# A change to a kernel

A Trainium2 kernel in Tile. Each change is traced through the code before it is run; then its result is given, and at the end why.

## The inputs

From the reference program:

~~~python
kernel_name = 'mk_gnn_resnorm_d1_gnn_r8_23a17b'
~~~

The reference program's inputs, by name, type and shape:

~~~text
x: float32 [12500, 160]
src: int32 [400000]
dst: int32 [400000]
edge_attr_4: float32 [400000, 4]
edge_attr_64: float32 [400000, 64]
node_vec1: float32 [12500, 1]
L0_gnn_lin1_ws: float32 [64, 64]
L0_gnn_lin1_wv: float32 [32, 32]
L0_gnn_fc_w1: float32 [64, 64]
L0_gnn_fc_w2: float32 [64, 224]
L0_gnn_sc_ws: float32 [64, 96]
L0_gnn_sc_wv: float32 [32, 32]
L0_gnn_lin2_ws: float32 [96, 96]
L0_gnn_lin2_wv: float32 [128, 32]
~~~

## The kernel

This version passes the check below.

~~~python
import math
from contextlib import ExitStack
import concourse.bass as bass
import concourse.tile as tile
from concourse import mybir
from concourse.bass import ds
from concourse.masks import make_identity
from concourse._compat import with_exitstack
F32 = mybir.dt.float32
I32 = mybir.dt.int32
I16 = mybir.dt.int16
BF16 = mybir.dt.bfloat16
U8 = mybir.dt.uint8
AF = mybir.ActivationFunctionType
OP = mybir.AluOpType
AX = mybir.AxisListType
ENG = mybir.EngineType
PSUM = bass.MemoryType.PSUM
P = 128
S = 64
V = 32
V3 = 3 * V
D = S + V3
TB = 5
BG = 25
EG = BG * TB * P
BT = 3
EB = BT * P
W = 16
Q = 4
KB = 4
SIDE = KB * BT
CT = 2 * SIDE
AHEAD = 3 * CT
NF = 4
OWN = 900
BATCH = 16
TURNS = "A"
SLOTS = (2,2,2,2)
EARLY = 4
LEAD = 8
MARGIN = 128
LATE = 7
NO = 16
NWT = 224
NPR = 2 * S + 3 * V3
ROWS = 4 * W
CYC = [(i, (i + 1) % 3, (i + 2) % 3) for i in range(3)]
PIECE = {k: n for n, k in enumerate(
    ("w2a", "w2b", "D0", "D1", "D2", "C0", "C1", "C2", "w1a", "w1b", "B0", "B1", "B2"))}
@with_exitstack
def gnn_kernel(
    ctx: ExitStack,
    tc: tile.TileContext,
    x,
    xs_t,
    xv_t,
    attr,
    src,
    dst,
    dst_b,
    ea,
    es_t,
    lin1_ws,
    lin1_wv,
    fc_w1,
    fc_w2,
    sc_ws,
    sc_wv,
    lin2_ws,
    lin2_wv,
    out,
):
    nc = tc.nc
    N = x.shape[0]
    NT = attr.shape[1]
    NP = NT * P
    G = src.shape[0]
    GT = src.shape[2]
    TT = G * GT
    NB = -(-TT // BT)
    RATE = round(N / NB)
    assert NP >= N - 1 + W
    consts = ctx.enter_context(tc.tile_pool(name="consts", bufs=1))
    dram = ctx.enter_context(tc.tile_pool(name="dram", bufs=1, space=bass.MemoryType.DRAM))
    h_tab = dram.tile([N, D], F32, name="h_tab")
    bounds = dram.tile([1, NB], I32, name="bounds")
    of_tile = dram.tile([1, NB * BT], I32, name="of_tile")
    least = dram.tile([1, 1], I32, name="least")
    in_order = ctx.enter_context(ExitStack())
    in_order.enter_context(tc.manual_schedule(
        engines={ENG.PE, ENG.DVE, ENG.Activation, ENG.Pool, ENG.SP}))
    rel = consts.tile([P, TT], I16, name="rel")
    rows = consts.tile([1, NB], I32, name="rows")
    early = consts.tile([1, 1], F32, name="early")
    zero = consts.tile([P, 1], F32, name="zero")
    nc.vector.memset(zero, 0.0)
    ones = consts.tile([1, P], F32, name="ones")
    nc.vector.memset(ones, 1.0)
    again = consts.tile([1, 1], I32, name="again")
    redo = consts.tile([1, 1], I32, name="redo")
    loads = ctx.enter_context(tc.tile_pool(name="loads", bufs=2))
    ends = ctx.enter_context(ExitStack())
    ends_pool = ends.enter_context(tc.tile_pool(name="ends", bufs=1))
    def quads(halves):
        out = []
        for t in range(0, max(halves), 2):
            out.append([(half, u) for half in range(2) for u in range(t, t + 2) if u < halves[half]])
        return out
    chunks = [(c, (SIDE, SIDE)) for c in range(0, TT - CT + 1, CT)]
    left = len(chunks) * CT
    if left < TT:
        assert BT <= TT - left < 2 * BT
        chunks.append((left, (BT, TT - left - BT)))
    def tile_of(c, half, u):
        t0, halves = chunks[c]
        return t0 + half * halves[0] + u
    steps = []
    for c, (_, halves) in enumerate(chunks):
        for i, slots in enumerate(quads(halves)):
            steps.append((c, i, [(tile_of(c, half, u), half, u) for half, u in slots]))
    slot_of = {}
    for _, _, tiles in steps:
        for t, _, _ in tiles:
            slot_of[t] = len(slot_of)
    aheads = {}
    def ahead(t):
        a0 = t // AHEAD * AHEAD
        if a0 not in aheads:
            n = min(AHEAD, TT - a0)
            idx = loads.tile([P, AHEAD], I32, name="idx")
            eat = loads.tile([P, AHEAD, 4], F32, name="eat")
            k = 0
            while k < n:
                g, u = divmod(a0 + k, GT)
                m = min(n - k, GT - u)
                nc.sync.dma_start(idx[:, k:k + m], src[g][:, u:u + m])
                nc.sync.dma_start(eat[:, k:k + m].rearrange("p t k -> p (t k)"),
                                  ea[g].rearrange("p t k -> p (t k)")[:, 4 * u:4 * (u + m)])
                k += m
            aheads[a0] = a0, idx, eat
        return aheads[a0]
    def index(t):
        a0, idx, _ = ahead(t)
        return idx[:, t - a0:t - a0 + 1]
    def by_slots(out, of, n, f):
        m = n // CT
        for u in range(SIDE if m else 0):
            at = u // 2 * 4 + u % 2
            o, i = out[:, at:at + 1], of[:, u:u + 1]
            f(bass.AP(tensor=o.tensor, offset=o.offset,
                      ap=[o.ap[0], [CT * o.ap[1][0], m], [2 * o.ap[1][0], 2], *o.ap[2:]]),
              bass.AP(tensor=i.tensor, offset=i.offset,
                      ap=[i.ap[0], [CT * i.ap[1][0], m], [SIDE * i.ap[1][0], 2], *i.ap[2:]]),
              u // BT, m)
        return m * CT
    def blocks_of(j):
        c, k = divmod(j, KB)
        n = -(-chunks[c][1][0] // BT)
        return 2 * KB * c + k, 2 * KB * c + n + k
    def in_pairs(a):
        return a.rearrange("o (c k h) -> o h c k", k=KB, h=2)
    ess = {}
    def load_chunk(c, queue=nc.sync):
        if c in ess:
            return
        t0, halves = chunks[c]
        es = ess[c] = loads.tile([2 * S, SIDE * P], F32, name="es")
        for half, n in enumerate(halves):
            to = es[half * S:(half + 1) * S]
            e0 = (t0 + half * halves[0]) * P
            queue.dma_start(to[:, :n * P], es_t[:, e0:e0 + n * P])
    ident = consts.tile([P, P], F32, name="ident")
    make_identity(nc, ident)
    iota_i = consts.tile([P, W], I32, name="iota_i")
    nc.gpsimd.iota(iota_i, pattern=[[1, W]], base=0, channel_multiplier=0)
    eps = consts.tile([P, 1], F32, name="eps")
    nc.vector.memset(eps, 1e-5)
    w1 = consts.tile([2 * S, 2 * S], F32, name="w1")
    nc.vector.memset(w1, 0.0)
    w2 = consts.tile([2 * S, NWT], F32, name="w2")
    l2 = consts.tile([P, 11, V3], F32, name="l2")
    nc.vector.memset(l2, 0.0)
    share = ends_pool.tile([1, NB], I32, name="share")
    even = NB // (2 * KB) * 2 * KB
    U = 4
    dt = ends_pool.tile([P, TT], I32, name="dt")
    base_f = ends_pool.tile([1, NB], F32, name="base_f")
    assert N % 4 == 0
    QN = N // 4
    CH = U * P
    starts = list(range(0, QN, CH))
    starts = starts[-1:] + starts[:-1]
    with tc.tile_pool(name="nodes", bufs=len(starts)) as nodes, tc.tile_pool(
        name="nodes_ps", bufs=6, space=PSUM
    ) as nps, tc.tile_pool(name="z_ps", bufs=2, space=PSUM) as zps:
        loaded = []
        def load(c0):
            cn = min(CH, QN - c0)
            xw = nodes.tile([P, 2, 2, CH], F32, name="xw")
            xz = nodes.tile([P, CH], F32, name="xz")
            for k, m in enumerate((xs_t, xv_t)):
                nc.sync.dma_start(xw[:, k, :, :cn],
                                  bass.AP(tensor=m.tensor, offset=m[0:1, c0:c0 + 1].offset,
                                          ap=[[2 * QN, P], [QN, 2], [1, cn]]))
            z = xv_t[2 * V:2 * V + 1, c0:c0 + 1]
            nc.sync.dma_start(xz[:, :cn], bass.AP(tensor=z.tensor, offset=z.offset,
                                                  ap=[[QN, P], [1, cn]]))
            loaded.append((c0, cn, xw, xz))
        load(starts[0])
        def spread(w, ap):
            return bass.AP(tensor=w.tensor, offset=w.offset, ap=[*ap, [1, w.shape[1]]])
        ws = ends_pool.tile([P, S], F32, name="ws")
        nc.scalar.dma_start(ws, spread(lin1_ws, [[S, S], [0, 2]]))
        wv = ends_pool.tile([P, V], F32, name="wv")
        for i in range(2):
            nc.scalar.dma_start(wv[i * S:(i + 1) * S], spread(lin1_wv, [[V, V], [0, 2]]))
        wz = ends_pool.tile([P, V], F32, name="wz")
        nc.scalar.dma_start(wz, spread(lin1_wv, [[V, V], [0, 4]]))
        NQ = -(-QN // P)
        at_k = ends_pool.tile([P, 4, NQ], F32, name="at_k")
        for q in range(4):
            t0, s = divmod(q * QN, P)
            nc.gpsimd.dma_start(at_k[:P - s, q], attr[s:, t0:t0 + NQ])
            if s:
                m = min(NQ, NT - t0 - 1)
                assert m == NQ or P - s >= QN - (NQ - 1) * P
                nc.gpsimd.dma_start(at_k[P - s:, q, :m], attr[:s, t0 + 1:t0 + 1 + m])
        nc.gpsimd.iota(share[:, :even], pattern=[[2 * KB * RATE, even // (2 * KB)], [RATE, KB], [KB * RATE, 2]],
                       base=0, channel_multiplier=0)
        nc.gpsimd.iota(share[:, even:], pattern=[[RATE, NB - even]], base=even * RATE, channel_multiplier=0)
        for c0 in starts[1:3]:
            load(c0)
        nc.scalar.dma_start(dt[0:1], dst[0:1])
        at = consts.tile([P, NT], F32, name="at")
        nc.scalar.dma_start(at, attr)
        for c0 in starts[3:]:
            load(c0)
        at_q = at_k.rearrange("p q b -> p b q")
        l1s = consts.tile([P, 2, S], F32, name="l1s")
        l1v = consts.tile([P, 2, 2, V], F32, name="l1v")
        l1z = consts.tile([P, 4, V], F32, name="l1z")
        halves = ends_pool.tile([P, 2], F32, name="halves")
        sides = ends_pool.tile([P, 2, 2], F32, name="sides")
        quarter = ends_pool.tile([P, 4], F32, name="quarter")
        nc.vector.tensor_reduce(halves, ident.rearrange("p (r h) -> p h r", h=2), AX.X, OP.add)
        nc.vector.tensor_scalar_mul(halves, halves, 1.0 / math.sqrt(S))
        nc.vector.tensor_mul(l1s, ws[:, None, :].to_broadcast([P, 2, S]),
                             halves[:, :, None].to_broadcast([P, 2, S]))
        nc.vector.tensor_reduce(sides, ident.rearrange("p (i r h) -> p h i r", i=2, h=2), AX.X, OP.add)
        nc.vector.tensor_scalar_mul(sides, sides, 1.0 / math.sqrt(V))
        nc.vector.tensor_mul(l1v, wv[:, None, None, :].to_broadcast([P, 2, 2, V]),
                             sides[:, :, :, None].to_broadcast([P, 2, 2, V]))
        nc.vector.tensor_reduce(quarter, ident.rearrange("p (c q) -> p q c", q=4), AX.X, OP.add)
        nc.vector.tensor_scalar_mul(quarter, quarter, 1.0 / math.sqrt(V))
        nc.vector.tensor_mul(l1z, wz[:, None, :].to_broadcast([P, 4, V]),
                             quarter[:, :, None].to_broadcast([P, 4, V]))
        scales = []
        def scale(most):
            for m, by in scales[:most]:
                nc.vector.tensor_scalar_mul(m, m, by)
            del scales[:most]
        def block_diagonal(name, w, n, scale, queue=nc.scalar):
            k = w.shape[0]
            m = consts.tile([n * k, n * k], F32, name=name)
            nc.vector.memset(m, 0.0)
            for i in range(n):
                queue.dma_start(m[i * k:(i + 1) * k, i * k:(i + 1) * k], w)
            if scale != 1.0:
                scales.append((m, scale))
            return m
        index(0)
        raw = ends_pool.tile([2 * S, NWT], F32, name="raw")
        for half in range(2):
            r = slice(half * S, (half + 1) * S)
            nc.sync.dma_start(w1[r, r], fc_w1)
            nc.sync.dma_start(raw[r], fc_w2)
        def bases():
            firsts = dt[0:1, 0:(even - 1) * BT + 1:BT].rearrange("o (c h k) -> o h c k", k=KB, h=2)
            for half in range(2):
                nc.vector.tensor_copy(in_pairs(rows[:, :even])[:, half], firsts[:, half])
            nc.vector.tensor_copy(rows[:, even:], dt[0:1, even * BT:(NB - 1) * BT + 1:BT])
            nc.vector.tensor_copy(base_f, rows)
            nc.vector.tensor_sub(share, rows, share)
            nc.vector.tensor_reduce(early, share, AX.X, OP.min)
            nc.vector.tensor_scalar(early, early, -float(MARGIN), None, op0=OP.is_lt)
        for c0, cn, xw, xz in loaded:
            if c0 == 3 * CH:
                bases()
            ht = nodes.tile([P, U, 4, D], F32, name="ht", bufs=3)
            pz = zps.tile([P, U, 4, V], F32, name="pz")
            b0 = c0 // P
            nb = -(-cn // P)
            blocks = [slice(u * P, min(cn, (u + 1) * P)) for u in range(nb)]
            n = min(cn, P)
            assert all(c.stop - c.start == n for c in blocks)
            for u, c in enumerate(blocks):
                nc.tensor.matmul(pz[:n, u].rearrange("p q c -> p (q c)"), xz[:, c],
                                 l1z.rearrange("p q c -> p (q c)"), start=True, stop=True)
            nc.vector.tensor_mul(
                ht[:n, :nb, :, P:], pz[:n, :nb],
                at_q[:n, b0:b0 + nb, :, None].to_broadcast([n, nb, 4, V]))
            for u, c in enumerate(blocks):
                ps = nps.tile([P, 2, 2, 2, S], F32, name="hp")
                for s in range(2):
                    for k, m in enumerate((l1s.rearrange("p h c -> p (h c)"),
                                           l1v.rearrange("p h i c -> p (h i c)"))):
                        nc.tensor.matmul(ps[:n, :, s, k], xw[:, k, s, c], m, start=True, stop=True)
                nc.vector.tensor_mul(
                    ht[:n, u, :, :P], ps[:n].rearrange("p h s k c -> p (h s) (k c)"),
                    at_q[:n, b0 + u, :, None].to_broadcast([n, 4, P]))
                to = h_tab.rearrange("(q r) d -> r q d", q=4)[c0 + u * P:c0 + u * P + n]
                if n == P:
                    nc.gpsimd.dma_start(to, ht[:, u])
                else:
                    for q in range(4):
                        nc.gpsimd.dma_start(to[:, q], ht[:n, u, q])
    lo_ps = ends.enter_context(tc.tile_pool(name="lo_ps", bufs=1, space=PSUM))
    lo = lo_ps.tile([P, -(-NB // 512) * 512], F32, name="lo")
    for b0 in range(0, NB, 512):
        b1 = min(NB, b0 + 512)
        nc.tensor.matmul(lo[:, b0:b1], ones, base_f[:, b0:b1], start=True, stop=True)
    load_chunk(0, nc.gpsimd)
    nc.gpsimd.dma_start(dt, dst)
    half_at = consts.tile([P, NT], F32, name="half_at")
    nc.vector.tensor_scalar_mul(half_at, at, 0.5)
    iota = consts.tile([P, W], F32, name="iota")
    nc.vector.tensor_copy(iota, iota_i)
    at_c = 0
    for a, b in ((64, 128), (0, 64), (192, 224), (160, 192), (128, 160)):
        nc.vector.tensor_scalar_mul(w2[:, at_c:at_c + b - a], raw[:, a:b], 1.0 / math.sqrt(64))
        at_c += b - a
    scs = consts.tile([S, V3], F32, name="scs")
    nc.sync.dma_start(scs, sc_ws)
    scv = block_diagonal("scv", sc_wv, 3, 1.0 / math.sqrt(V), nc.sync)
    al_s = 0.25 / math.sqrt(96)
    al_v = 0.25 / math.sqrt(128)
    maps = [("s", 0, ("w1a", "w1b"), lin2_ws, 0, 0, al_s)]
    maps += [("v", 0, (f"B{i}",), lin2_wv, S, i * V, al_v) for i in range(3)]
    for i, j, l in CYC:
        maps += [("s", 1 + i, (f"C{i}",), lin2_ws, S, 0, al_s / math.sqrt(3)),
                 ("v", 1 + i, ("w2a", "w2b"), lin2_wv, 0, i * V, al_v),
                 ("v", 1 + i, (f"D{j}",), lin2_wv, S + V, l * V, -al_v / math.sqrt(2)),
                 ("v", 1 + i, (f"D{l}",), lin2_wv, S + V, j * V, al_v / math.sqrt(2))]
    terms = {}
    for to, part, pieces, w, r0, c0, by in maps:
        for k, piece in enumerate(pieces):
            four, at_p = divmod(PIECE[piece], 4)
            if four == 3:
                at_p = 3 - (len(PIECE) - 1) % 4 + at_p
            m = terms.setdefault((to, part, four), len(terms))
            at_r = at_p * V
            r = l2[at_r:at_r + V, m, c0:c0 + w.shape[1]]
            nc.sync.dma_start(r, w[r0 + k * V:r0 + (k + 1) * V])
            scales.append((r, by))
    assert len(terms) == 11
    scales.append((scs, 1.0 / math.sqrt(S)))
    def relative(out, of, b0, m):
        l = lo[:, 2 * b0:2 * b0 + 1]
        nc.vector.tensor_tensor(
            out, of, bass.AP(tensor=l.tensor, offset=l.offset,
                             ap=[l.ap[0], [2 * KB * l.ap[1][0], m], [l.ap[1][0], 2]]), op=OP.subtract)
    for t in range(by_slots(rel, dt, TT, relative), TT):
        nc.vector.tensor_tensor(rel[:, slot_of[t]:slot_of[t] + 1], dt[:, t:t + 1],
                                lo[:, t // BT:t // BT + 1], op=OP.subtract)
    ends.close()
    sums = ctx.enter_context(tc.tile_pool(name="sums", bufs=1))
    acc = sums.tile([V3, 2, NP], F32, name="acc")
    ZP = 16
    assert NP % ZP == 0
    def clear(k):
        c = slice(k * (NP // ZP), (k + 1) * (NP // ZP))
        nc.scalar.copy(acc[:, :, c], zero[:V3, :, None].to_broadcast([V3, 2, NP // ZP]))
    class Banks:
        def __init__(self, pool, name, cols, bufs):
            self.tiles = [pool.tile([P, cols], F32, name=f"{name}{k}") for k in range(bufs)]
            self.next = 0
        def tile(self, shape, dtype, name, tag=None):
            t = self.tiles[self.next]
            self.next = (self.next + 1) % len(self.tiles)
            flat = t[:shape[0], :math.prod(shape[1:])]
            names = "abc"[:len(shape) - 1]
            return flat.rearrange(f"p ({' '.join(names)}) -> p {' '.join(names)}",
                                  **dict(zip(names[1:], shape[2:])))
    def hidden(pool, psum, es, halves, t0, n):
        ph = psum.tile([2 * S, Q * P], F32, name="ph", tag="misc")
        hid = pool.tile([2 * S, Q * P], F32, name="hid")
        ends = [max(0, min(n, m - t0)) for m in halves]
        assert ends[0] >= ends[1]
        for k, c0, c1 in ((2 * S, 0, ends[1]), (S, ends[1], ends[0])):
            if c1 > c0:
                c = slice(c0 * P, c1 * P)
                nc.tensor.matmul(ph[:k, c], w1[:k, :k], es[:k, t0 * P + c0 * P:t0 * P + c1 * P],
                                 start=True, stop=True)
                nc.scalar.activation(hid[:k, c], ph[:k, c], AF.Silu, scale=1.0 / math.sqrt(64))
        return hid
    def gather(pool, idx, behind=None):
        hg = pool.tile([P, Q, D], F32, name="hg")
        for t, i in enumerate(idx):
            got = nc.gpsimd.indirect_dma_start(
                out=hg[:, t, :], out_offset=None, in_=h_tab,
                in_offset=bass.IndirectOffsetOnAxis(ap=i, axis=0))
            if behind and behind.get(t) is not None:
                tc.add_manual_dep(got.ins, behind[t], mybir.DependencyInfo(
                    mybir.DependencyClass.Sync, mybir.DependencyReason.DATA), reason="pace")
        return hg
    own = [n for n in range(OWN + EARLY + 6, len(steps) - 4, OWN) if len(steps[n][2]) == Q]
    by_bytes = h_tab.rearrange("n d -> (n d)").bitcast(U8)
    row_bytes = 4 * D
    def places(pool, n):
        at_bytes = pool.tile([Q, P], I32, name="at_bytes")
        for k, (t, _, _) in enumerate(steps[n][2]):
            g, u = divmod(t, GT)
            with nc.allow_non_contiguous_dma(reason="the indices of one tile"):
                nc.sync.dma_start(at_bytes[k:k + 1], src[g][:, u:u + 1].rearrange("p u -> u p"))
        return at_bytes
    queues = {"S": (ENG.SP, nc.sync), "A": (ENG.Activation, nc.scalar)}
    supply, begun = [], {"S": [], "A": []}
    turn_of = [0]
    all_landed = []
    def rows_of(pool, at_bytes):
        hq = pool.tile([P, Q, D], F32, name="hq")
        landed = tc.alloc_semaphore(f"landed{len(all_landed)}")
        group = f"rows{len(all_landed)}"
        all_landed.append(landed)
        flat_hq = hq.rearrange("p t d -> p (t d)").bitcast(U8)
        left = {(t, p) for t in range(Q) for p in range(P)}
        def batch(t, p0, engine, queue):
            _, values = nc.values_load_multi_w_load_instructions(
                at_bytes[t:t + 1, p0:p0 + BATCH], engines=[engine], min_val=0,
                max_val=(N - 1) * row_bytes,
                skip_runtime_bounds_check_because="every entry of src is the index of a node")
            def one(p, v):
                left.discard((t, p))
                row = queue.dma_start(flat_hq[p:p + 1, t * row_bytes:(t + 1) * row_bytes],
                                      by_bytes[ds(v, row_bytes)][None])
                row.then_inc(landed, 16)
                tc.no_tile_sem_insts.add(row.ins.name)
                tc.add_to_no_dep_group(group, row.ins)
            return [lambda p=p, v=v: one(p, v) for p, v in enumerate(values, p0)]
        def all_there():
            tc.declare_fence(nc.vector.wait_ge(landed, 16 * Q * P).ins, group=group)
            return hq
        return all_there, [lambda engine, queue, t=t, p0=p0: batch(t, p0, engine, queue)
                           for t in range(Q) for p0 in range(0, P, BATCH)], left
    def some_rows(most):
        for _ in range(most):
            who = TURNS[turn_of[0]]
            turn_of[0] = (turn_of[0] + 1) % len(TURNS)
            if not begun[who] and supply:
                begun[who].extend(supply.pop(0)(*queues[who]))
            if begun[who]:
                begun[who].pop(0)()
    weighed, summed = [], []
    def weights(psum, hid, slots):
        pw = psum.tile([P, Q, 256], F32, name="pw")
        for t, (half, c) in sorted(enumerate(slots), key=lambda k: (k[1][1], k[1][0])):
            r = slice(half * S, (half + 1) * S)
            weighed.append(nc.tensor.matmul(pw[:, t, :NWT], hid[r, c * P:(c + 1) * P], w2[r],
                                            start=True, stop=True).ins.name)
        return pw
    def products(pool, pw, hg, n, between=None):
        pr = pool.tile([P, Q, NPR], F32, name="pr", bufs=3)
        full = pr[:, :n, PIECE["w2a"] * V:]
        two = bass.AP(tensor=full.tensor, offset=full.offset,
                      ap=[full.ap[0], full.ap[1], [(PIECE["w1a"] - PIECE["w2a"]) * V, 2], [1, S]])
        nc.vector.tensor_mul(
            two,
            pw[:, :n, :2 * S].rearrange("p t (k c) -> p t k c", k=2),
            hg[:, :n, None, :S].to_broadcast([P, n, 2, S]))
        if between:
            between.pop(0)()
        for k, first in enumerate(("D0", "C0", "B0")):
            first = PIECE[first] * V
            nc.vector.tensor_mul(
                pr[:, :n, first:first + V3].rearrange("p t (i c) -> p t i c", i=3),
                pw[:, :n, None, 2 * S + k * V:2 * S + (k + 1) * V].to_broadcast([P, n, 3, V]),
                hg[:, :n, S:].rearrange("p t (i c) -> p t i c", i=3))
            if between:
                between.pop(0)()
        return pr
    def select(pool, r, e):
        oh = pool.tile([P, W], F32, name="oh")
        nc.vector.tensor_tensor(oh, r.to_broadcast([P, W]), iota, op=OP.is_equal)
        sel = pool.tile([P, 1, 4, W], F32, name="sel1")
        nc.vector.tensor_mul(sel, oh[:, None, None, :].to_broadcast([P, 1, 4, W]),
                             e[:, None, :, None].to_broadcast([P, 1, 4, W]))
        return sel
    sorted_eat = {}
    def by_slot(t):
        a0, _, eat = ahead(t)
        if a0 not in sorted_eat:
            n = min(AHEAD, TT - a0)
            eas = loads.tile([P, AHEAD, 4], F32, name="eas")
            m = n // CT
            for u in range(0, SIDE if m else 0, 2):
                o, i = eas[:, 2 * u:2 * u + 1], eat[:, u:u + 1]
                nc.scalar.copy(
                    bass.AP(tensor=o.tensor, offset=o.offset,
                            ap=[o.ap[0], [4 * CT, m], [4, 2], [8, 2], [1, 4]]),
                    bass.AP(tensor=i.tensor, offset=i.offset,
                            ap=[i.ap[0], [4 * CT, m], [4, 2], [4 * SIDE, 2], [1, 4]]))
            m *= CT
            for k in range(m, n):
                o = slot_of[a0 + k] - a0
                nc.scalar.copy(eas[:, o], eat[:, k])
            sorted_eat[a0] = eas
        return sorted_eat[a0]
    def one_hot(tiles, pw):
        n = len(tiles)
        t0 = slot_of[tiles[0][0]]
        oh = pw[:, :n, NWT:NWT + W]
        nc.vector.tensor_tensor(oh, rel[:, t0:t0 + n, None].to_broadcast([P, n, W]),
                                iota[:, None, :].to_broadcast([P, n, W]), op=OP.is_equal)
        return oh
    def select_quad(pool, tiles, oh):
        n = len(tiles)
        u = slot_of[tiles[0][0]] % AHEAD
        sel = pool.tile([P, Q, 4, W], F32, name="sel", bufs=3)
        nc.vector.tensor_mul(
            sel[:, :n], oh[:, :, None, :].to_broadcast([P, n, 4, W]),
            by_slot(tiles[0][0])[:, u:u + n, :, None].to_broadcast([P, n, 4, W]))
        return sel
    def add_tile(pa, half, sel, t, pr, start, stop):
        summed.append(nc.tensor.matmul(pa[half * ROWS:(half + 1) * ROWS, :NPR],
                                       sel[:, t].rearrange("p k w -> p (k w)"), pr,
                                       start=start, stop=stop).ins.name)
    def turned(psum, sa, tt, b, n):
        pt = psum.tile([P, 512], F32, name="pt", tag="misc")
        k = n * ROWS
        for four in range(4):
            c = min(four * P, NPR - P)
            nc.tensor.transpose(pt[:, four * P:four * P + k], sa[:k, c:c + P], ident[:k, :k])
        by = pt.rearrange("c (f b k n) -> c f k b n", f=4, b=2, k=4)
        nc.scalar.copy(tt[:, :6, b:b + n].rearrange("c (f k) b n -> c f k b n", f=2),
                       by[:, :2, 1:, :n])
        nc.scalar.copy(tt[:, 6:, b:b + n], by[:, 2:, 0, :n])
    def second(pool, psum, tt, nb):
        po = psum.tile([V3, 2, NO, W], F32, name="po", tag="misc")
        for k, to in enumerate("sv"):
            of = [key for key in terms if key[0] == to]
            for n, (_, part, four) in enumerate(of):
                assert part and four < 2 or not part and four >= 2
                r = slice(P - V if four == 3 else 0, P)
                a = tt[r, four * 3 + part - 1 if part else 4 + four]
                nc.tensor.matmul(po[:, k, :nb], l2[r, terms[to, part, four]], a[:, :nb],
                                 start=(n == 0), stop=(n == len(of) - 1))
        os = pool.tile([V3, 2, NO, W], F32, name="os", bufs=1)
        nc.scalar.copy(os[:, :, :nb], po[:, :, :nb])
        return os
    def add(base, os, b):
        window = acc[:, :, ds(base, W)]
        nc.vector.tensor_add(window, window, os[:, :, b])
    def finish(fin, psum, t0, nt, p, most=NF):
        whole = nt if p == P else nt - 1
        xt = fin.tile([P, most, D], F32, name="xt", bufs=2)
        held = []
        if whole < nt:
            nc.vector.memset(xt[:, whole], 0.0)
        parts = [(slice(t0 * P, (t0 + whole) * P), slice(0, whole), P)] if whole else []
        if whole < nt:
            parts.append((slice((t0 + whole) * P, (t0 + whole) * P + p), slice(whole, nt), p))
        for nodes_of, k, n in parts:
            nc.sync.dma_start(xt[:n, k], x[nodes_of, :].rearrange("(t p) d -> p t d", p=n))
        def turn(k):
            if not held:
                held.extend(fin.tile([P, most, *shape], F32, name=name) for name, shape in (
                    ("g", [V3]), ("y", [D]), ("st", [6]), ("mv", [2]), ("rs", [])))
            g, y = held[:2]
            c = (t0 + k) * P
            pp = psum.tile([P, 512], F32, name="pp", tag="misc")
            for m in range(2):
                nc.tensor.transpose(pp[:, m * V3:(m + 1) * V3], acc[:, m, c:c + P], ident[:V3, :V3])
            half = half_at[:, t0 + k:t0 + k + 1]
            nc.scalar.activation(g[:, k], pp[:, :V3], AF.Tanh, scale=half)
            pg = pp[:, 2 * V3:2 * V3 + D]
            def gate():
                nc.vector.scalar_tensor_tensor(pg[:, :S], g[:, k, :S], 1.0, pp[:, :S],
                                               op0=OP.add, op1=OP.mult)
                nc.vector.scalar_tensor_tensor(
                    pg[:, S:].rearrange("p (c i) -> p i c", i=3),
                    g[:, k, None, S:].to_broadcast([P, 3, V]), 1.0,
                    pp[:, V3:2 * V3].rearrange("p (i c) -> p i c", i=3),
                    op0=OP.add, op1=OP.mult)
                nc.vector.scalar_tensor_tensor(y[:, k], pg, half, xt[:, k],
                                               op0=OP.mult, op1=OP.add)
            return gate
        def moments():
            _, y, st, mv, _ = held
            for k in range(nt):
                nc.vector.bn_stats(st[:, k], y[:, k])
            for k in range(nt):
                nc.vector.bn_aggr(mv[:, k], st[:, k])
        def root():
            mv, rs = held[3:]
            nc.scalar.activation(rs[:, :nt], mv[:, :nt, 1], AF.Sqrt, bias=eps)
        def norm():
            _, y, _, mv, rs = held
            nc.vector.reciprocal(rs[:, :nt], rs[:, :nt])
            for k in range(nt):
                nc.vector.tensor_scalar(y[:, k], y[:, k], mv[:, k, 0:1], rs[:, k:k + 1],
                                        op0=OP.subtract, op1=OP.mult)
            for nodes_of, k, n in parts:
                nc.sync.dma_start(out[nodes_of, :].rearrange("(t p) d -> p t d", p=n), y[:n, k])
        return [lambda k=k: turn(k) for k in range(nt)] + [
            moments, root, norm]
    tiles_of_nodes = -(-N // P)
    LAST = NF
    jobs = [(t, min(NF, tiles_of_nodes - LAST - t), P)
            for t in range(0, tiles_of_nodes - LAST, NF)]
    last_job = (tiles_of_nodes - LAST, LAST, N - (tiles_of_nodes - 1) * P)
    with tc.tile_pool(
        name="fin", bufs=1
    ) as fin, tc.tile_pool(
        name="mine", bufs=2
    ) as mine, tc.tile_pool(
        name="late", bufs=2
    ) as late, tc.tile_pool(name="edge", bufs=2) as edge, tc.tile_pool(
        name="deep", bufs=5
    ) as deep, tc.tile_pool(name="banks", bufs=1, space=PSUM) as banks:
        pw_ps = Banks(banks, "pw", Q * 256, 2)
        pa_ps = Banks(banks, "pa", 512, 2)
        misc_ps = Banks(banks, "misc", 512, 2)
        hids = {}
        def farthest(pool):
            far = pool.tile([P, 2], F32, name="far", bufs=1)
            def of(k, op):
                nc.vector.tensor_reduce(far[:, k:k + 1], rel, AX.X, op)
            def both():
                nc.vector.tensor_scalar(far[:, 0:1], far[:, 0:1], -float(W - 1), None, op0=OP.add)
                nc.vector.tensor_scalar(far[:, 1:2], far[:, 1:2], -1.0, None, op0=OP.mult)
                nc.vector.tensor_tensor(far[:, 0:1], far[:, 0:1], far[:, 1:2], op=OP.max)
                pf = misc_ps.tile([1, P], F32, name="pf", tag="misc")
                nc.tensor.transpose(pf, far[:, 0:1], ident)
                out = pool.tile([1, 1], F32, name="out_of", bufs=1)
                nc.vector.tensor_reduce(out, pf, AX.X, OP.max)
                nc.vector.tensor_scalar(again, out, 0.0, float(G), op0=OP.is_gt, op1=OP.mult)
                nc.vector.tensor_scalar(out, out, 0.0, None, op0=OP.is_gt)
                nc.vector.tensor_tensor(redo, early, out, op=OP.max)
            return {20: lambda: of(0, OP.max), 22: lambda: of(1, OP.min), 24: both}
        def fetch(n):
            if n < len(steps):
                c, i, tiles = steps[n]
                if i == 0:
                    load_chunk(c)
                for t, _, _ in tiles:
                    ahead(t)
        at_of, hq_of, left_of = {}, {}, {}
        def fetch_rows(n):
            for m in own:
                if n == max(1, m - OWN - EARLY - 8):
                    at_of[m] = places(mine, m)
                if n == m - OWN - EARLY - 4:
                    nc.vector.tensor_scalar_mul(at_of[m], at_of[m], float(row_bytes))
                if n == m - OWN - EARLY - 1:
                    hq_of[m], jobs, left_of[m] = rows_of(mine, at_of[m])
                    supply.extend(jobs)
                assert n != m - EARLY - 2 or not left_of[m]
            some_rows(SLOTS[0])
        def hide(n):
            if n >= len(steps):
                return
            c, i, _ = steps[n]
            if i % 2:
                return
            load_chunk(c)
            hids[c, i // 2] = hidden(edge, misc_ps, ess[c], chunks[c][1], 2 * i, 4)
        CHN = 500
        def self_connection(c0):
            cn = min(CHN, N - c0)
            xs = loads.tile([S, CHN], F32, name="xs2", bufs=1)
            nc.sync.dma_start(xs[:, :cn], xs_t[:, c0:c0 + cn])
            xv = loads.tile([V3, CHN], F32, name="xv2", bufs=1)
            nc.sync.dma_start(xv[:, :cn], xv_t[:, c0:c0 + cn])
            def part(k, w, t):
                p = misc_ps.tile([V3, CHN], F32, name="psc", tag="misc")
                nc.tensor.matmul(p[:, :cn], w, t[:, :cn], start=True, stop=True)
                return lambda: nc.vector.tensor_add(acc[:, k, c0:c0 + cn], acc[:, k, c0:c0 + cn],
                                                    p[:, :cn])
            return [lambda: part(0, scs, xs), lambda: part(1, scv, xv)]
        pas = {}
        tts = {}
        turns = []
        maps_due, turns_due, adds = [], [], []
        def due(queue, n):
            out = []
            while queue and queue[0][0] <= n:
                out.append(queue.pop(0)[1:])
            return out
        def close(j, n):
            sa = late.tile([P, NPR], F32, name="sa")
            nc.scalar.copy(sa, pas.pop(j)[:, :NPR])
            turns_due.append((n + (1 if n + LATE >= len(steps) else 2), j, sa))
        def turn_blocks(n, j, sa):
            if not turns:
                tts[0] = late.tile([P, 8, NO, W], F32, name="tt", bufs=1)
            turned(misc_ps, sa, tts[0], len(turns), 2)
            turns.extend((2 * j, 2 * j + 1))
            if len(turns) == NO or NB - 2 * j - 2 in (30, 20, 10, 4, 0):
                done = list(turns)
                turns.clear()
                maps_due.append((n + 1, done))
        def output(n, blocks):
            while adds:
                for a in add_up(adds[0][0]):
                    add(*a)
            os = second(late, misc_ps, tts[0], len(blocks))
            at_base = {}
            run = sorted(blocks)
            while run:
                m = 1
                while m < len(run) and run[m] == run[0] + m:
                    m += 1
                _, values = nc.values_load_multi_w_load_instructions(
                    rows[0:1, run[0]:run[0] + m], engines=[ENG.DVE], min_val=0, max_val=N - 1,
                    skip_runtime_bounds_check_because="every entry of dst is the index of a node")
                at_base.update(zip(run[:m], values))
                run = run[m:]
            soon = n + LATE >= len(steps)
            adds.extend((n + (1 if soon else 2), b, os, k, at_base[b]) for k, b in enumerate(blocks))
        assert NB % 2 == 0
        ended = set()
        def sum_up(n, tiles, pr, sel):
            for slot, (t, half, u) in sorted(enumerate(tiles), key=lambda k: (k[1][2], k[1][1])):
                k, m = divmod(u, BT)
                j = t // CT * KB + k
                b = blocks_of(j)[half]
                assert b == t // BT
                if j not in pas and m == 0:
                    pas[j] = pa_ps.tile([P, 512], F32, name="pa")
                stop = m == BT - 1 or t == TT - 1
                add_tile(pas[j], half, sel, slot, pr[:, slot], start=(m == 0), stop=stop)
                if stop:
                    ended.add(b)
                    if set(blocks_of(j)) <= ended:
                        close(j, n)
        def add_up(n):
            if not adds or adds[0][0] > n:
                return []
            _, b, os, k, base = adds.pop(0)
            waiting.discard(blocks_of(b // 2)[b % 2])
            return [(base, os, k)]
        waiting = set(range(NB))
        to_do = list(jobs)
        turning, doing = [], []
        def begin():
            if to_do and not turning and not doing:
                t, nt, p = to_do[0]
                end = (t + nt - 1) * P + p
                if not waiting or min(waiting) * RATE >= end + MARGIN:
                    job = finish(fin, misc_ps, *to_do.pop(0))
                    turning.extend(job[:nt])
                    doing.extend(job[nt:])
        with in_order:
            fetch(0)
            hide(0)
            waits = []
            weighed_by, summed_by = {}, {}
            pieces = list(range(0, N, CHN))
            products_due = []
            checks = farthest(late)
            for n, (c, i, tiles) in enumerate(steps):
                if 2 <= n < 2 + ZP // 2:
                    for k in range(2):
                        clear(2 * (n - 2) + k)
                if 1 <= n < 10:
                    scale(3)
                if n in checks:
                    checks[n]()
                if n == 2:
                    fetch(n + 4)
                fetch(n + LEAD)
                fetch_rows(n)
                hg = hq_of.pop(n) if n in own else gather(
                    deep, [index(t) for t, _, _ in tiles], {2: weighed_by.get(n - 2)})
                pw = weights(pw_ps, hids[c, i // 2], [(half, u - i // 2 * 4) for _, half, u in tiles])
                weighed_by[n] = weighed[-1]
                rest = turning.pop(0)() if turning else None
                step_on = not rest and doing.pop(0) if doing and not turning and not rest else None
                ready = []
                def first(n=n):
                    if rest:
                        rest()
                    ready.extend(add_up(n))
                if n + 3 >= len(steps):
                    while ready or adds and adds[0][0] <= n:
                        ready.extend(add_up(n))
                        add(*ready.pop(0))
                oh = one_hot(tiles, pw)
                sel = select_quad(edge, tiles, oh) if n + 2 >= len(steps) else None
                if n in own:
                    hg = hg()
                pr = products(edge, pw, hg, len(tiles), [first, lambda n=n: ready.extend(add_up(n))])
                if not sel:
                    sel = select_quad(edge, tiles, oh)
                for a in ready:
                    add(*a)
                if step_on:
                    step_on()
                begin()
                some_rows(SLOTS[1])
                waits.append((tiles, pr, sel))
                if n + 1 == len(steps):
                    for blocks, in due(maps_due, n):
                        output(n, blocks)
                    for j, sa in due(turns_due, n):
                        turn_blocks(n, j, sa)
                while len(waits) > (2 if n + 4 < len(steps) else 1):
                    sum_up(n, *waits.pop(0))
                if n >= 2:
                    summed_by[n - 2] = summed[-1]
                some_rows(SLOTS[2])
                hide(n + 2)
                for blocks, in due(maps_due, n):
                    output(n, blocks)
                for j, sa in due(turns_due, n):
                    turn_blocks(n, j, sa)
                if products_due:
                    products_due.pop(0)()()
                some_rows(SLOTS[3])
                if n % 30 == 13 and pieces:
                    products_due.extend([lambda: (lambda: None)] * 3 + self_connection(pieces.pop(0)))
            assert not pieces and not products_due and not scales
            assert not supply and not any(begun.values())
            nc.gpsimd.drain()
            last_steps = finish(fin, misc_ps, *last_job, most=LAST)
            n = len(steps)
            while waits:
                sum_up(n, *waits.pop(0))
            while turns_due or maps_due:
                n += 1
                for blocks, in due(maps_due, n):
                    output(n, blocks)
                for j, sa in due(turns_due, n):
                    turn_blocks(n, j, sa)
            assert len(adds) <= NO
            n += 2
            while adds:
                for a in add_up(n) + add_up(n):
                    add(*a)
            while turning or doing or to_do:
                begin()
                for f in turning:
                    f()()
                for f in doing:
                    f()
                turning.clear()
                doing.clear()
            for f in last_steps[:LAST]:
                f()()
            for f in last_steps[LAST:]:
                f()
        n_redo = nc.values_load(redo[0:1, 0:1], min_val=0, max_val=1)
        with tc.For_i(0, n_redo, 1):
            n_again = nc.values_load(again[0:1, 0:1], min_val=0, max_val=G)
            for half in range(2):
                nc.sync.dma_start(
                    bounds[:, :even].rearrange("o (c h k) -> o h c k", k=KB, h=2)[:, half],
                    in_pairs(rows[:, :even])[:, half])
            nc.sync.dma_start(bounds[:, even:], rows[:, even:])
            for t in range(BT):
                nc.sync.dma_start(of_tile[0].rearrange("(b t) -> b t", t=BT)[:, t:t + 1],
                                  bounds[0, :, None])
            with tc.For_i(0, n_again, 1) as g, tc.For_i(0, GT, 1) as k:
                t = g * GT + k
                idx = loads.tile([P, 1], I32, name="idx1", bufs=1)
                nc.sync.dma_start(idx, src[ds(g, 1), :, ds(k, 1)].rearrange("o p t -> p (o t)"))
                eat = loads.tile([P, 4], F32, name="eat1", bufs=1)
                nc.sync.dma_start(eat, ea[ds(g, 1), :, ds(k, 1)].rearrange("o p t k -> p (o t k)"))
                base0 = loads.tile([P, 1], I32, name="base1", bufs=1)
                nc.sync.dma_start(base0, of_tile[0:1, ds(t, 1)].to_broadcast([P, 1]))
                to = loads.tile([P, 1], I32, name="to1", bufs=1)
                nc.sync.dma_start(to, dst[:, ds(t, 1)])
                line = loads.tile([1, P], I32, name="line1", bufs=1)
                with nc.allow_non_contiguous_dma(reason="one tile's destinations"):
                    nc.sync.dma_start(line, dst[:, ds(t, 1)].rearrange("p o -> o p"))
                ends = loads.tile([1, 2], I32, name="ends1", bufs=1)
                for k, op in enumerate((OP.min, OP.max)):
                    nc.vector.tensor_reduce(ends[:, k:k + 1], line, AX.X, op)
                nc.sync.dma_start(least, ends[:, 0:1])
                low = loads.tile([P, 1], I32, name="low1", bufs=1)
                nc.sync.dma_start(low, least.to_broadcast([P, 1]))
                es = loads.tile([2 * S, SIDE * P], F32, name="es")
                nc.sync.dma_start(es[:S, :P], es_t[:, ds(t * P, P)])
                hid = hidden(edge, misc_ps, es, (1, 0), 0, 1)
                hg = gather(deep, [idx])
                pr = products(edge, weights(pw_ps, hid, [(0, 0)]), hg, 1)
                r = edge.tile([P, 1], F32, name="r", bufs=1)
                had = edge.tile([P, 2], F32, name="had", bufs=1)
                nc.vector.tensor_tensor(r, to, base0, op=OP.subtract)
                nc.vector.tensor_scalar(had[:, 0:1], r, 0.0, None, op0=OP.is_ge)
                nc.vector.tensor_scalar(had[:, 1:2], r, float(W), float(2 * NP), op0=OP.is_lt,
                                        op1=OP.mult)
                nc.vector.tensor_mul(had[:, 0:1], had[:, 0:1], had[:, 1:2])
                nc.vector.tensor_tensor(r, to, low, op=OP.subtract)
                nc.vector.tensor_add(r, r, had[:, 0:1])
                first = nc.values_load(ends[0:1, 0:1], min_val=0, max_val=N - 1)
                last = nc.values_load(ends[0:1, 1:2], min_val=0, max_val=N - 1)
                with tc.For_i(first, last + 1, W) as base:
                    base = nc.s_assert_within(
                        base, 0, N - 1, skip_runtime_bounds_check_because="it is at most `last`")
                    pa = pa_ps.tile([P, 512], F32, name="pa")
                    sel = select(late, r, eat)
                    add_tile(pa, 0, sel, 0, pr[:, 0], start=True, stop=True)
                    sa = late.tile([P, NPR], F32, name="sa")
                    nc.scalar.copy(sa[:ROWS], pa[:ROWS, :NPR])
                    tt = late.tile([P, 8, NO, W], F32, name="tt", bufs=1)
                    turned(misc_ps, sa, tt, 0, 1)
                    add(base, second(late, misc_ps, tt, 1), 0)
                    nc.vector.tensor_scalar_add(r, r, -float(W))
            for pool, job, most in [(fin, job, NF) for job in jobs] + [(fin, last_job, LAST)]:
                job_steps = finish(pool, misc_ps, *job, most=most)
                for f in job_steps[:job[1]]:
                    f()()
                for f in job_steps[job[1]:]:
                    f()
_WEIGHTS = ["lin1_ws", "lin1_wv", "fc_w1", "fc_w2", "sc_ws", "sc_wv", "lin2_ws", "lin2_wv"]
def kernel(**inputs):
    import numpy as _np
    import concourse.bacc as _bacc
    import concourse.tile as _tile
    from concourse import mybir as _mybir
    from concourse.bass_utils import run_bass_kernel_spmd as _run
    def given(name):
        return _np.asarray(inputs[name])
    x, src, dst = given("x"), given("src"), given("dst")
    n, e = x.shape[0], src.shape[0]
    nt = -(-(n - 1 + W) // P)
    attr = _np.zeros(nt * P, x.dtype)
    attr[:n] = given("node_vec1")[:, 0]
    tiles = BG * TB
    laid = {
        "x": x,
        "xs_t": x[:, :S].T,
        "xv_t": x[:, S:].reshape(n, V, 3).transpose(2, 1, 0).reshape(V3, n),
        "attr": attr.reshape(nt, P).T,
        "src": src.reshape(-1, tiles, P).transpose(0, 2, 1),
        "dst": dst.reshape(-1, P).T,
        "dst_b": dst.reshape(-1, EG),
        "ea": given("edge_attr_4").reshape(-1, tiles, P, 4).transpose(0, 2, 1, 3),
        "es_t": given("edge_attr_64").T,
        **{k: given(f"L0_gnn_{k}") for k in _WEIGHTS},
    }
    nc = _bacc.Bacc("TRN2", target_bir_lowering=False, num_devices=1)
    arrays, args = {}, []
    for name, a in laid.items():
        a = _np.ascontiguousarray(a)
        arrays[f"in_{name}_dram"] = a
        args.append(nc.dram_tensor(f"in_{name}_dram", a.shape, _mybir.dt.from_np(a.dtype),
                                   kind="ExternalInput").ap())
    args.append(nc.dram_tensor("out_0_dram", x.shape, F32, kind="ExternalOutput").ap())
    with _tile.TileContext(nc) as tc:
        gnn_kernel(tc, *args)
    r = _run(nc, [arrays], core_ids=[0])
    return r.results[0]["out_0_dram"]
~~~

## The check

Each version is built for the chip and then run in the instruction-level simulator with its race detector on. The run must end, and the outputs must be finite and agree with the reference within bounds. A version can fail by a data race, a semaphore race, a deadlock, NaN or inf, wrong values, a read of memory that it has not written, or a refusal by the build. The simulator fills memory that was never written with NaN and refuses most reads of bytes that still belong to an earlier tile. Tile gives a tile its slot at its first write; tiles of one tag take their slots in the order in which the code first writes them, while other ready work may be reordered; a deadlock over slots is found when the kernel is built.

## Change 1, to the kernel above

~~~diff
--- before.py
+++ after.py
@@ -31,7 +31,7 @@
 KB = 4
 SIDE = KB * BT
 CT = 2 * SIDE
-AHEAD = 3 * CT
+AHEAD = 2 * CT
 NF = 4
 OWN = 900
 BATCH = 16
@@ -95,13 +95,13 @@
     early = consts.tile([1, 1], F32, name="early")
     zero = consts.tile([P, 1], F32, name="zero")
     nc.vector.memset(zero, 0.0)
-    ones = consts.tile([1, P], F32, name="ones")
-    nc.vector.memset(ones, 1.0)
     again = consts.tile([1, 1], I32, name="again")
     redo = consts.tile([1, 1], I32, name="redo")
     loads = ctx.enter_context(tc.tile_pool(name="loads", bufs=2))
     ends = ctx.enter_context(ExitStack())
     ends_pool = ends.enter_context(tc.tile_pool(name="ends", bufs=1))
+    ones = ends_pool.tile([1, P], F32, name="ones")
+    nc.vector.memset(ones, 1.0)
     def quads(halves):
         out = []
         for t in range(0, max(halves), 2):
@@ -232,7 +232,7 @@
         for c0 in starts[1:3]:
             load(c0)
         nc.scalar.dma_start(dt[0:1], dst[0:1])
-        at = consts.tile([P, NT], F32, name="at")
+        at = ends_pool.tile([P, NT], F32, name="at")
         nc.scalar.dma_start(at, attr)
         for c0 in starts[3:]:
             load(c0)
@@ -384,7 +384,7 @@
                                   **dict(zip(names[1:], shape[2:])))
     def hidden(pool, psum, es, halves, t0, n):
         ph = psum.tile([2 * S, Q * P], F32, name="ph", tag="misc")
-        hid = pool.tile([2 * S, Q * P], F32, name="hid")
+        hid = pool.tile([2 * S, Q * P], F32, name="hid", bufs=3)
         ends = [max(0, min(n, m - t0)) for m in halves]
         assert ends[0] >= ends[1]
         for k, c0, c1 in ((2 * S, 0, ends[1]), (S, ends[1], ends[0])):
@@ -665,7 +665,7 @@
                 return
             load_chunk(c)
             hids[c, i // 2] = hidden(edge, misc_ps, ess[c], chunks[c][1], 2 * i, 4)
-        CHN = 500
+        CHN = 250
         def self_connection(c0):
             cn = min(CHN, N - c0)
             xs = loads.tile([S, CHN], F32, name="xs2", bufs=1)
@@ -693,18 +693,18 @@
             turns_due.append((n + (1 if n + LATE >= len(steps) else 2), j, sa))
         def turn_blocks(n, j, sa):
             if not turns:
-                tts[0] = late.tile([P, 8, NO, W], F32, name="tt", bufs=1)
+                tts[0] = late.tile([P, 8, NO, W], F32, name="tt", bufs=2)
             turned(misc_ps, sa, tts[0], len(turns), 2)
             turns.extend((2 * j, 2 * j + 1))
             if len(turns) == NO or NB - 2 * j - 2 in (30, 20, 10, 4, 0):
                 done = list(turns)
                 turns.clear()
-                maps_due.append((n + 1, done))
-        def output(n, blocks):
+                maps_due.append((n + (1 if n + LATE >= len(steps) else 3), done, tts[0]))
+        def output(n, blocks, tt):
             while adds:
                 for a in add_up(adds[0][0]):
                     add(*a)
-            os = second(late, misc_ps, tts[0], len(blocks))
+            os = second(late, misc_ps, tt, len(blocks))
             at_base = {}
             run = sorted(blocks)
             while run:
@@ -754,6 +754,7 @@
         with in_order:
             fetch(0)
             hide(0)
+            hide(2)
             waits = []
             weighed_by, summed_by = {}, {}
             pieces = list(range(0, N, CHN))
@@ -767,8 +768,8 @@
                     scale(3)
                 if n in checks:
                     checks[n]()
-                if n == 2:
-                    fetch(n + 4)
+                if n == 0:
+                    fetch(n + 6)
                 fetch(n + LEAD)
                 fetch_rows(n)
                 hg = hq_of.pop(n) if n in own else gather(
@@ -801,8 +802,8 @@
                 some_rows(SLOTS[1])
                 waits.append((tiles, pr, sel))
                 if n + 1 == len(steps):
-                    for blocks, in due(maps_due, n):
-                        output(n, blocks)
+                    for blocks, tt in due(maps_due, n):
+                        output(n, blocks, tt)
                     for j, sa in due(turns_due, n):
                         turn_blocks(n, j, sa)
                 while len(waits) > (2 if n + 4 < len(steps) else 1):
@@ -810,15 +811,15 @@
                 if n >= 2:
                     summed_by[n - 2] = summed[-1]
                 some_rows(SLOTS[2])
-                hide(n + 2)
-                for blocks, in due(maps_due, n):
-                    output(n, blocks)
+                hide(n + 4)
+                for blocks, tt in due(maps_due, n):
+                    output(n, blocks, tt)
                 for j, sa in due(turns_due, n):
                     turn_blocks(n, j, sa)
                 if products_due:
                     products_due.pop(0)()()
                 some_rows(SLOTS[3])
-                if n % 30 == 13 and pieces:
+                if n % 15 == 13 and pieces:
                     products_due.extend([lambda: (lambda: None)] * 3 + self_connection(pieces.pop(0)))
             assert not pieces and not products_due and not scales
             assert not supply and not any(begun.values())
@@ -829,8 +830,8 @@
                 sum_up(n, *waits.pop(0))
             while turns_due or maps_due:
                 n += 1
-                for blocks, in due(maps_due, n):
-                    output(n, blocks)
+                for blocks, tt in due(maps_due, n):
+                    output(n, blocks, tt)
                 for j, sa in due(turns_due, n):
                     turn_blocks(n, j, sa)
             assert len(adds) <= NO
@@ -904,7 +905,7 @@
                     add_tile(pa, 0, sel, 0, pr[:, 0], start=True, stop=True)
                     sa = late.tile([P, NPR], F32, name="sa")
                     nc.scalar.copy(sa[:ROWS], pa[:ROWS, :NPR])
-                    tt = late.tile([P, 8, NO, W], F32, name="tt", bufs=1)
+                    tt = late.tile([P, 8, NO, W], F32, name="tt", bufs=2)
                     turned(misc_ps, sa, tt, 0, 1)
                     add(base, second(late, misc_ps, tt, 1), 0)
                     nc.vector.tensor_scalar_add(r, r, -float(W))
~~~

### Trace

1. Hunks in order.
 - `AHEAD = 2 * CT`: 72 becomes 48 tiles; tags `idx`, `eat`, `eas` in `loads` (2 slots each).
 - `ones` and `at` move from `consts` to `ends_pool`, which closes at `ends.close()`.
 - `hid` in `edge` gets 3 slots.
 - `CHN` 500 to 250: tags `xs2`, `xv2`, the misc PSUM tile `psc`, columns of `acc`; the trigger becomes `n % 15 == 13`.
 - `tt` in `late` gets 2 slots in both places; `maps_due` entries carry the tile and wait 3 steps instead of 1 (1 near the end); `output` takes `tt`.
 - `hide(2)` is added before the loop, and `hide(n + 2)` becomes `hide(n + 4)`.
 - The fetch of step 6 moves from step 2 (`fetch(n + 4)`) to step 0 (`fetch(n + 6)`).

2. Sizes. They follow from the printed input shapes and the code. GT = 125, and `assert BT <= TT - left < 2 * BT`, an even NB and the old pacing fit G = 25, TT = 3125, N = 12500. That gives 130 chunks plus 5 tiles, halves (3, 2), 130*6 + 2 = 782 steps, NB = 1042, RATE = 12, NP = 12544. `own` is `range(910, 778, 900)`, which is empty, so the row semaphores and `mine` drop out. These numbers are used below.

3. AHEAD. A window is now 12 steps. `fetch(n + LEAD)` opens window w at n = 12w - 8; windows 0 and 1 take the two slots, and window 2 opens at n = 16 over window 0. Window 0's gathers ended at step 11 and its `eat` was read by the `eas` copies at step 0. `eas` of window w is first written at step 12w, over window w-2, last read at step 12(w-1) - 1. Does `by_slot` survive 48? Both 48 and the chunk starts are multiples of 24, so `u = slot_of[...] % AHEAD` stays within one window. Last window: a0 = 3120 = 65*48, n = 5, m = 0, and the `range(m, n)` loop copies all five. No column is missed.

4. `ones` and `at`. `ones` is read only by the `lo` matmuls; `at` only by `tensor_scalar_mul(half_at, at, 0.5)`. Both reads are written before `ends.close()`. `finish` reads `half_at`, still in `consts`, and the `at` in `by_slots` is a local integer. Tile's releases order the later `acc` writes behind these reads. Both moves hold.

5. Hidden tiles. Before the loop steps 0-1 and 2-3 have tiles. At n = 0 `hide(4)` fills the third slot. At n = 2 `hide(6)` takes the first slot, whose last reader is the step 1 matmul, already issued. Every chunk has 6 steps, the last 2, so the parity of n equals that of i and no pair is skipped. With two slots this would have clashed; three suffice.

6. Does `es` for `hide(n + 4)` arrive? `hide(6)` at n = 2 needs chunk 1, which `fetch(6)` now loads at n = 0 into the second slot. Chunk 2 is loaded at n = 4 (`fetch(12)`) over chunk 0, whose last reader is `hide(4)` at n = 0. Chunk 3 loads at n = 10, and chunk 1's last hide is at n = 6. The SP queue never waits on a reader that is issued later; no cycle of waits is formed.

7. The misc banks. `hide(0)` and `hide(2)` take one each. In the loop a `ph` is written by PE and read by Silu before another misc tile needs that bank; the pool tiles persist, so their accesses are tracked by Tile. The `pp` of `turn` is read by `rest` inside `products`, before `hide(n + 4)` is written. No consumer loses its bank in program order.

8. Two `tt` slots. A set is normally 8 values of j, 12 steps. The short sets are the risk: the condition gives j = 504..505, 506..510, 511..515, 516..518, 519..520. Closures fall on chunk steps 1, 2, 4, 5. j503 closes its sums for step 755 and turns at 759, so its output is due at 762. j506 (step 760) turns at 764 and begins the third tile, reusing that slot after the output was issued. Set 511..515 finishes turning at 776, output at 777; j519 turns at about 781, again later. The slot is always read, in program order, before it is refilled.

9. Queue shape. `due` strips the first field, giving `(done, tt)`. All three call sites (final step, main, after the loop) unpack two names and call `output(n, blocks, tt)`. An entry due later at the head only delays a sooner one; it loses nothing. `output` flushes `adds` before the single `os` slot is rewritten, so `assert len(adds) <= NO` holds.

10. Self connection pacing. 50 pieces start at 13 + 15p; the last at 748, its five pops at 749..753, under 782, so `assert not pieces and not products_due` holds. Could `finish` read `acc` before its piece is added? Piece p is complete at 18 + 15p. First job, end 512: `min(waiting) * 12 >= 640` needs blocks below 54, hence the set of chunks 6-7, whose sums end near step 49, turn 51, output 54, adds from 56. Piece 2 (columns 500..749) is done at 48. For end 12032, piece 48 is done at 738, and block 1013 is summed only at about step 760. A middle end of 5120 needs piece 20 at 318 against roughly 337. The slack grows, as 15/250 = 0.06 step per node is less than 0.0625. The longer map delay only adds slack.

11. First clears and weights: `clear` covers n = 2..9 and the first piece's add comes at 17. About 22 scales finish within `scale(3)` at n = 1..9, before the first map. `xs2` has one slot, reused every 15 steps after use within 5.

12. Space, main phase, bytes per partition: consts 19616, loads 18496, `acc` 100352, fin 9376, late 22464, edge 29248, deep 12800; total 212352. About 208 KiB is usable by the Trainium skill's SBUF page, so only a few hundred bytes are left. The first phase (`nodes` 102400, `ends_pool` about 23 KiB, consts, loads) is smaller. PSUM banks are unchanged: 4 + 2 + 2.

13. Redo loop: `hidden`, `tt` and `sa` use the same tags with consistent `bufs`; each trip writes the columns of `tt` that `second(..., 1)` reads.

14. Weighing. No fault followed from any step. The riskiest new access is the reuse of a `tt` slot by the third set after a short one, closed by `maps_due` being served two steps before j506 turns. Residual doubt lies in the pacing of step 10. The forecast is a pass.

Verdict before the run: it passes the check (chance of passing: 88 in 100).

### Result

The version passed the check.

## Why change 1 passed

A near version read memory that it had not written, or went out of bounds:

~~~text
RuntimeError: Attempt to read data for sbuf tensor tt_1209 (id: 152) accessed memory that's partially uninitialized
~~~

From that version to this one:

~~~diff
--- before.py
+++ after.py
@@ -700,10 +700,10 @@
                 done = list(turns)
                 turns.clear()
-                maps_due.append((n + (1 if n + LATE >= len(steps) else 3), done))
-        def output(n, blocks):
+                maps_due.append((n + (1 if n + LATE >= len(steps) else 3), done, tts[0]))
+        def output(n, blocks, tt):
             while adds:
                 for a in add_up(adds[0][0]):
                     add(*a)
-            os = second(late, misc_ps, tts[0], len(blocks))
+            os = second(late, misc_ps, tt, len(blocks))
             at_base = {}
             run = sorted(blocks)
@@ -769,6 +769,6 @@
                 if n in checks:
                     checks[n]()
-                if n == 2:
-                    fetch(n + 4)
+                if n == 0:
+                    fetch(n + 6)
                 fetch(n + LEAD)
                 fetch_rows(n)
@@ -803,6 +803,6 @@
                 waits.append((tiles, pr, sel))
                 if n + 1 == len(steps):
-                    for blocks, in due(maps_due, n):
-                        output(n, blocks)
+                    for blocks, tt in due(maps_due, n):
+                        output(n, blocks, tt)
                     for j, sa in due(turns_due, n):
                         turn_blocks(n, j, sa)
@@ -813,6 +813,6 @@
                 some_rows(SLOTS[2])
                 hide(n + 4)
-                for blocks, in due(maps_due, n):
-                    output(n, blocks)
+                for blocks, tt in due(maps_due, n):
+                    output(n, blocks, tt)
                 for j, sa in due(turns_due, n):
                     turn_blocks(n, j, sa)
@@ -831,6 +831,6 @@
             while turns_due or maps_due:
                 n += 1
-                for blocks, in due(maps_due, n):
-                    output(n, blocks)
+                for blocks, tt in due(maps_due, n):
+                    output(n, blocks, tt)
                 for j, sa in due(turns_due, n):
                     turn_blocks(n, j, sa)
~~~

The risky place is the longer wait for the maps. j = 7 ends a set of eight: its last tile is in step 11, it is summed at 13 and turned at 15. `output` is now due at 18. Meanwhile j = 8 (step 13) is turned at 17, where `turns` is empty and `tts[0] = late.tile(...)` binds a new tile. In the near version `second(late, misc_ps, tts[0], len(blocks))` at 18 therefore read that new tile for 16 blocks, although only j = 8's two had been copied in by `turned`. The message names a `tt` tile as partially uninitialized, which fits; that this is the very trip is likely, as the message gives no step.

In the version that passed, `maps_due.append((..., done, tts[0]))` stores the tile when its set ends, and `output(n, blocks, tt)` reads that one. The old delay of 1 put `output` at 16, ahead of the rebinding at 17, so there `tts[0]` was still right. Two slots let the new tile be written while the old one is still to be read.

The deciding rule is in the code: `tts` is a dictionary, and an entry of it read late gives its newest value. The stated check, refusing unwritten bytes, catches it.

On a chip. No chip run of this version is shown, and a pass in the simulator leaves that open.

The trace in hindsight. Steps 8 and 9 bear on the outcome: slot reuse is shown to come after each read (output at 762, j506 at 764), and the tuple `(done, tt)` is followed to all three calls. What neither says is why the tile must travel: j504 turns at 761 and rebinds `tts[0]` before the output at 762. The reason for the pass is therefore only partly reached. Steps 3, 8, 10 and 12 lean on step 2's N and G; the pass settles the pacing doubt for the tested inputs in the simulator only.

To carry over. When a change postpones a consumer that finds its tile through a shared variable, check whether the producer rebinds that variable before the consumer is issued; a second slot gives room for both tiles but does not keep the name.
